# A change to a kernel

A Trainium2 kernel in raw Bass. Each change is traced through the code before it is run; then its result is given, and at the end why.

## The inputs

From the reference program:

~~~python
kernel_name = 'mk_decoder_postln_d4_seqx_r4_d8b339'
~~~

The reference program's inputs, by name, type and shape:

~~~text
x: float32 [2, 1024, 256]
ctx_1024: float32 [2, 77, 256]
mask_BxSxS2_ik1: int32 [2, 1024, 77]
mask_BxSxS2_if1: int32 [2, 1024, 77]
L0_attn_Wq: float32 [256, 256]
L0_attn_bq: float32 [256]
L0_attn_Wdown: float32 [256, 64]
L0_attn_bdown: float32 [64]
L0_attn_Wup: float32 [64, 512]
L0_attn_bup: float32 [512]
L0_attn_Wout: float32 [256, 256]
L0_attn_bout: float32 [256]
L0_xattn_Wq: float32 [256, 256]
L0_xattn_bq: float32 [256]
L0_xattn_Wk: float32 [256, 256]
L0_xattn_bk: float32 [256]
L0_xattn_Wv: float32 [256, 256]
L0_xattn_bv: float32 [256]
L0_xattn_Wo: float32 [256, 256]
L0_xattn_bo: float32 [256]
L0_ffn_w_gate: float32 [1024, 256]
L0_ffn_w_up: float32 [1024, 256]
L0_ffn_w_down: float32 [256, 1024]
L1_attn_wq: float32 [256, 256]
L1_attn_w_down: float32 [256, 128]
L1_attn_wk_up: float32 [128, 256]
L1_attn_wv_up: float32 [128, 256]
L1_attn_wo: float32 [256, 256]
L1_xattn_hW: float32 [256, 256]
L1_xattn_hb: float32 [256]
L1_xattn_cW: float32 [256, 256]
L1_xattn_cb: float32 [256]
L1_xattn_qW: float32 [256, 256]
L1_xattn_qb: float32 [256]
L1_xattn_kW: float32 [256, 256]
L1_xattn_kb: float32 [256]
L1_xattn_vW: float32 [256, 256]
L1_xattn_vb: float32 [256]
L1_xattn_oW: float32 [256, 256]
L1_xattn_ob: float32 [256]
L1_ffn_wr: float32 [256, 8]
L1_ffn_br: float32 [8]
L1_ffn_w1: float32 [8, 256, 1024]
L1_ffn_b1: float32 [8, 1024]
L1_ffn_w2: float32 [8, 1024, 256]
L1_ffn_b2: float32 [8, 256]
L2_attn_Wq: float32 [1024, 256]
L2_attn_Wk: float32 [1024, 256]
L2_attn_Wv: float32 [1024, 256]
L2_attn_Wo: float32 [256, 1024]
L2_attn_Wg: float32 [1024, 256]
L2_attn_Wog: float32 [1024, 256]
L2_attn_Wd: float32 [16, 256]
L2_attn_bd: float32 [16]
L2_attn_norm_w: float32 [1024]
L2_xattn_Wq: float32 [256, 256]
L2_xattn_bq: float32 [256]
L2_ffn_Wr: float32 [256, 8]
L2_ffn_W1: float32 [8, 256, 1024]
L2_ffn_W2: float32 [8, 1024, 256]
L3_attn_Wq: float32 [1024, 256]
L3_attn_Wk: float32 [1024, 256]
L3_attn_Wv: float32 [1024, 256]
L3_attn_Wo: float32 [256, 1024]
L3_attn_bo: float32 [256]
L3_xattn_Wq: float32 [256, 256]
L3_xattn_bq: float32 [256]
L3_xattn_Wk: float32 [256, 256]
L3_xattn_bk: float32 [256]
L3_xattn_Wv: float32 [256, 256]
L3_xattn_bv: float32 [256]
L3_xattn_Wo: float32 [256, 256]
L3_xattn_bo: float32 [256]
L3_ffn_w1: float32 [1024, 256]
L3_ffn_b1: float32 [1024]
L3_ffn_w2: float32 [256, 1024]
L3_ffn_b2: float32 [256]
~~~

## The kernel

This version passes the check below. Parts that the changes do not touch are left out, as marked.

~~~python
from contextlib import ExitStack
import numpy as np
import concourse.bass as bass
from concourse import mybir
F32 = mybir.dt.float32
BF16 = mybir.dt.bfloat16
I32 = mybir.dt.int32
ALU = mybir.AluOpType
ACT = mybir.ActivationFunctionType
X_AXIS = mybir.AxisListType.X
P = 128
B, T, D = 2, 1024, 256
N = B * T
KT = D // P
CW = 512
NCH = N // CW
S2 = 77
H = 16
DH = D // H
G = 4
NG = H // G
TT = T // P
MASKED = -1.0e30
class Mem:
    def __init__(self, nc, name):
        self.nc, self.name, self.ctx, self.sems = nc, name, ExitStack(), []
    def __enter__(self):
        return self
    def __exit__(self, *a):
        self.ctx.__exit__(*a)
        if self.sems and a[0] is None:
            self.nc.clear_and_free_semaphores(self.sems)
            self.nc.all_engine_barrier()
    def sb(self, name, shape, dt=F32):
        return self.ctx.enter_context(self.nc.sbuf_tensor(f"{self.name}_{name}", shape, dt))
    def ps(self, name, shape, dt=F32):
        return self.ctx.enter_context(self.nc.psum_tensor(f"{self.name}_{name}", shape, dt))
    def sem(self, name):
        self.sems.append(self.nc.alloc_semaphore(f"{self.name}_{name}"))
        return self.sems[-1]
def over(ap, n):
    return ap.unsqueeze(1).broadcast_to([ap.shape[0], n, ap.shape[1]])
# ... lines 43 to 46 left out
        self.nc, self.A = nc, A
        sb = nc.alloc_sbuf_tensor
        self.xT = sb("xT", [P, KT, N], F32)
        self.yT = sb("yT", [P, KT, N], F32)
        self.ident = sb("ident", [P, P], F32)
# ... lines 52 to 57 left out
        self.loaded = nc.alloc_semaphore("core_loaded")
# ... lines 59 to 63 left out
    A = core.A
    with nc.Block() as block:
        @block.sync
        def _(sp):
            sp.dma_start(core.xT[:], A["xT"]).then_inc(core.loaded, 16)
            sp.dma_start(core.ident[:], A["ident"]).then_inc(core.loaded, 16)
            sp.wait_ge(core.loaded, 32)
        @block.vector
        def _(dve):
            nc.vector.memset(core.mean_w[:], 1.0 / D).then_inc(core.ones_set, 1)
            nc.vector.memset(core.eps[:], 1e-5).then_inc(core.ones_set, 1)
            nc.vector.memset(core.one[:], 1.0).then_inc(core.ones_set, 1)
            dve.wait_ge(core.ones_set, 3)
def layernorm_stage(nc, core):
# ... lines 78 to 80 left out
    yT, xT = core.yT, core.xT
    PAIR = 2
# ... lines 83 to 85 left out
        sq = m.sb("sq", [P, PAIR, KT, CW])
        root = m.sb("root", [P, PAIR, CW])
        rstd = m.sb("rstd", [P, PAIR, CW])
        block = m.ctx.enter_context(nc.Block())
# ... lines 90 to 106 left out
        def _(act):
            with act.Fori(0, NCH // PAIR) as i:
                for u in range(PAIR):
                    act.wait_ge(s["centred"], base + i * PAIR + u + 1)
                    act.wait_ge(s["var_summed"], base + i * PAIR)
                    nc.scalar.activation(sq[:, u, :, :], yT[:, :, bass.ds(i * PAIR * CW + u * CW, CW)],
                                         ACT.Square).then_inc(s["squared"], 1)
                for u in range(PAIR):
                    act.wait_ge(s["var_summed"], base + i * PAIR + u + 1)
                    act.wait_ge(s["rstd"], base + i * PAIR)
                    nc.scalar.activation(root[:, u, :], var[:, u, :], ACT.Sqrt,
                                         bias=core.eps[:]).then_inc(s["root"], 1)
# ... lines 119 to 138 left out
        def _(sp):
            sp.dma_start(core.A["out"], core.xT[:]).then_inc(stored, 16)
            sp.wait_ge(stored, 16)
def paged_attention_stage(nc, core):
    A = core.A
    xT, yT = core.xT, core.yT
    name = "L1_attn"
    NI = B * NG
# ... lines 147 to 157 left out
    parts_dram = [nc.dram_tensor(f"{name}_{n}_parts", (NP3, NI, G * DH, T), BF16, kind="Internal").ap() for n in "qk"]
# ... lines 159 to 161 left out
    with ExitStack() as both:
        v_all = both.enter_context(nc.sbuf_tensor(f"{name}_v_all", [P, NI, TT, P], F32))
        with Mem(nc, name + "_qkv") as m:
# ... lines 165 to 175 left out
            Y = [m.ps(f"Y{n}", [P, 2, 2, CW]) for n in range(2)]
            loaded, unit_mm, lat_ready, v_copied = m.sem("loaded"), m.sem("unit_mm"), m.sem("lat_ready"), m.sem("v_copied")
# ... lines 178 to 186 left out
            def _(sp):
                for dst, src in ((wdown, "wdown"), (wq, "wq"), (wv, "wv"), (wk, "wk"), (cos, "cos"), (sin, "sin")):
                    sp.dma_start(dst[:], A[f"{name}_{src}"]).then_inc(loaded, 16)
                with sp.Fori(0, B) as b:
                    for r in range(NR):
                        sp.wait_ge(part_done[2], b * NR + r + 1)
                        for g in range(2):
                            dst = parts_dram[r // 2][:, bass.ds(b * NG + r % 2 * 2 + g, 1), :, :]
                            sp.dma_start(dst.rearrange("c i p t -> p (c i) t"),
                                         parts[g * G * DH:(g + 1) * G * DH, r % 2, :, :]).then_inc(stored[r % 2], 16)
                for par in range(2):
                    sp.wait_ge(stored[par], 16 * B * NR)
# ... lines 199 to 234 left out
            def _(act):
                act.wait_ge(v_set, 1)
                with act.Fori(0, B) as b:
# ... lines 238 to 246 left out
                    for g in range(NG):
                        src = Y[0][:].rearrange("p a b (t h d) -> p (a b t) h d", t=2, d=DH)[:, :, g * G:(g + 1) * G, :]
                        dst = v_all[:, bass.ds(b * NG + g, 1), :, :].rearrange("p o t (j e) -> p (o t) j e", e=32)[:, :, :, 0:DH]
# ... lines 250 to 271 left out
            def _(pool):
                nc.gpsimd.memset(v_all[:], 0.0).then_inc(v_cleared, 1)
                pool.wait_ge(v_cleared, 1)
                nc.gpsimd.memset(v_all[:].rearrange("p i t (j e) -> p (i t j) e", e=32)[:, :, DH:DH + 1], 1.0).then_inc(v_set, 1)
                with pool.Fori(0, B) as b:
                    for r in range(NR):
                        pool.wait_ge(part_done[0], b * NR + r + 1)
                        nc.gpsimd.tensor_tensor(rest[:, r % 2, :], full[:, r % 2, :], parts[:, r % 2, 0, :],
                                                ALU.subtract).then_inc(rest_done, 1)
                        pool.wait_ge(part_done[1], b * NR + r + 1)
                        nc.gpsimd.tensor_tensor(parts[:, r % 2, 2, :], rest[:, r % 2, :], parts[:, r % 2, 1, :],
                                                ALU.subtract).then_inc(part_done[2], 1)
        with Mem(nc, name) as m:
# ... lines 285 to 298 left out
            inv = m.sb("inv", [P, G * T // P])
# ... lines 300 to 304 left out
            Tp = m.ps("T", [P, P])
# ... lines 306 to 328 left out
            def _(sp):
                sp.dma_start(wout[:], A[f"{name}_wout"]).then_inc(static_loaded, 16)
                sp.dma_start(page_f[:], A["page_row"][0:1, :]).then_inc(static_loaded, 16)
                def load(it, par):
                    for stack, which in ((Q, 0), (K, 1)):
                        for n, part in enumerate(PARTS[which]):
                            src = parts_dram[which][part:part + 1, bass.ds(it, 1), :, :].rearrange("c i (j d) t -> (c i d) j t", d=DH)
# ... lines 336 to 470 left out
            def _(dve):
# ... lines 472 to 515 left out
                for b in range(B):
                    for mt in range(KT):
                        cols = slice(b * T, (b + 1) * T)
# ... lines 519 to 536 left out
def head_mixing_stage(nc, core):
    A = core.A
    xT, yT = core.xT, core.yT
    LAT = 64
    U = 4
    NI = N // P // U
    SCALE = float(DH) ** -0.5
    with Mem(nc, "L0_attn") as m:
# ... lines 545 to 575 left out
            m.sem(n) for n in ("loaded", "staged", "q_mm", "lat_ready", "kv_mm", "biased", "turned_c", "turned_s", "rotated",
                               "prod_done", "sc_done", "max_done", "centred", "exp_done", "den_done", "den_inv", "pv_prod",
                               "pv_sum", "o_ready", "oT_mm", "oT_ready", "out_mm", "added")]
        block = m.ctx.enter_context(nc.Block())
# ... lines 580 to 583 left out
        def _(sp):
            for dst, src in STATIC:
                sp.dma_start(dst[:], A[f"L0_attn_{src}"]).then_inc(loaded, 16)
# ... lines 587 to 666 left out
        def _(dve):
            dve.wait_ge(loaded, ALL)
            def bias(n, u):
# ... lines 670 to 675 left out
                kv, bkv = [t.rearrange("p (h r d) -> p h r d", h=H, r=2) for t in (kv_ps[p][:], bup[:])]
# ... lines 677 to 706 left out
            def add(n, u):
                cols = bass.ds(n * P, P)
# ... lines 709 to 724 left out
def context_attention_stage(nc, core, name, pre, masked, add_q, out_proj):
    A = core.A
    xT, yT = core.xT, core.yT
    NI = T // CW
# ... lines 729 to 731 left out
    with Mem(nc, name) as m:
# ... lines 733 to 736 left out
        kT = m.sb("kT", [P, KT, B * S2])
        v = m.sb("v", [S2, B, D])
        hT = m.sb("hT", [P, B, KT, CW]) if pre else None
        qT = m.sb("qT", [P, B, KT, CW])
# ... lines 741 to 754 left out
            m.sem(n) for n in ("loaded", "ctx_mm", "ctx_ready", "kv_mm", "k_ready", "v_ready", "keep_set", "fill_set", "h_mm",
                               "h_ready", "q_mm", "q_ready", "s_mm", "kept", "filled", "max_done", "centred", "exp_done",
                               "den_done", "den_inv", "p_ready", "p_turned", "pT_ready", "o_mm", "o_ready", "out_mm", "added")]
        block = m.ctx.enter_context(nc.Block())
        ALL = 16 * (len(names) + 1 + masked)
        @block.sync
        def _(sp):
            sp.dma_start(ctxT[:], A["ctxT"]).then_inc(loaded, 16)
            for n in names:
                sp.dma_start(wt[n][:], A[f"{name}_{n}"]).then_inc(loaded, 16)
            if masked:
                sp.dma_start(mask_i[:], A[f"{name}_mask"]).then_inc(loaded, 16)
# ... lines 767 to 858 left out
        def _(dve):
# ... lines 860 to 867 left out
            with dve.Fori(0, NI) as i:
                for u in range(B):
# ... lines 870 to 873 left out
                    src = sp3
                    if masked:
# ... lines 876 to 879 left out
                        src = s[:, u, :, :]
# ... lines 881 to 895 left out
                for u in range(B):
                    cols = bass.ds(i * CW + u * T, CW)
# ... lines 898 to 906 left out
def masked_heads_stage(nc, core):
    A = core.A
    xT, yT = core.xT, core.yT
# ... lines 910 to 914 left out
    with Mem(nc, name) as m:
# ... lines 916 to 921 left out
        wo = m.sb("ow", [P, NG, D])
# ... lines 923 to 927 left out
        kT = m.sb("kT", [P, NG, B * S2])
        v = m.sb("v", [S2, B, R * 32])
        qT = m.sb("qT", [P, 2, NG, P])
# ... lines 931 to 944 left out
        block = m.ctx.enter_context(nc.Block())
# ... lines 946 to 948 left out
        def _(sp):
            sp.dma_start(ctxT[:], A["ctxT"]).then_inc(loaded, 16)
            for dst, src in STATIC:
                sp.dma_start(dst[:], A[f"{name}_{src}"]).then_inc(loaded, 16)
        @block.tensor
        def _(pe):
# ... lines 955 to 966 left out
            def front(n, b, i):
                cols = bass.ds(i * P + b * T, P)
# ... lines 969 to 1039 left out
        def _(dve):
# ... lines 1041 to 1071 left out
            def add(n, b, i):
                cols = bass.ds(i * P + b * T, P)
# ... lines 1074 to 1097 left out
def bit_ffn_stage(nc, core):
    A = core.A
    xT, yT = core.xT, core.yT
    F = 1024
    FT = F // P
    NT = N // P
    with Mem(nc, "L0_ffn") as m:
# ... lines 1105 to 1138 left out
        block = m.ctx.enter_context(nc.Block())
        W = [(wg, "gw"), (wu, "uw"), (wd, "dw")]
        @block.sync
        def _(sp):
            for n, (_, src) in enumerate(W):
                sp.wait_ge(s["w_mult"], n)
                sp.dma_start(w32[:], A[f"L0_ffn_{src}"]).then_inc(s["w_loaded"], 16)
# ... lines 1146 to 1239 left out
        def _(dve):
# ... lines 1241 to 1296 left out
            def add(n):
                cols = bass.ds(n * P, P)
# ... lines 1299 to 1314 left out
def float_ffn_stage(nc, core):
    A = core.A
    xT, yT = core.xT, core.yT
    F = 1024
    FT = F // P
# ... lines 1320 to 1323 left out
    with Mem(nc, "L3_ffn") as m:
# ... lines 1325 to 1331 left out
        wo = m.sb("wo", [P, FT * D])
# ... lines 1333 to 1342 left out
        block = m.ctx.enter_context(nc.Block())
        STATIC = [(w1, "w1"), (b1, "b1"), (w2f, "w2"), (b2, "b2")]
        @block.sync
        def _(sp):
            for dst, src in STATIC:
                sp.dma_start(dst[:], A[f"L3_ffn_{src}"]).then_inc(s["loaded"], 16)
# ... lines 1349 to 1368 left out
        def _(act):
            act.wait_ge(s["loaded"], 16 * len(STATIC))
            with act.Fori(0, NCH) as i:
                for f in range(NF):
                    act.wait_ge(s["h_mm"], i * NF + f + 1)
                    act.wait_ge(s["hq_done"], i * NF + f - 1) if f >= 2 else act.wait_ge(s["hq_done"], i * NF)
                    for r in range(2):
                        last = nc.scalar.activation(h[:, f % 2, r * CW:(r + 1) * CW], h_ps[f % 2][:, r, :], ACT.Relu,
                                                    bias=b1[:, 2 * f + r:2 * f + r + 1])
                    last.then_inc(s["relu_done"], 1)
        @block.vector
        def _(dve):
# ... lines 1381 to 1404 left out
            with dve.Fori(0, NCH) as i:
# ... lines 1406 to 1413 left out
                cols = bass.ds(i * CW, CW)
# ... lines 1415 to 1429 left out
        for kt in range(KT):
# ... lines 1431 to 1439 left out
def experts_stage(nc, core, name, func):
    A = core.A
    xT, yT = core.xT, core.yT
    F = 1024
    FT = F // P
    NF = FT // 2
    with Mem(nc, name) as m:
# ... lines 1447 to 1459 left out
        w_loaded = [s["w_loaded0"], s["w_loaded1"]]
        block = m.ctx.enter_context(nc.Block())
        STEPS = NCH
        @block.sync
        def _(sp):
            sp.dma_start(b1[:], A[f"{name}_b1"]).then_inc(s["bias_loaded"], 16)
            sp.dma_start(b2[:], A[f"{name}_b2"]).then_inc(s["bias_loaded"], 16)
            for ep in range(E_ // 2):
                for u in range(2):
                    e = ep * 2 + u
                    if ep:
                        sp.wait_ge(s["added"], (e - 1) * STEPS)
                    sp.dma_start(w1[u][:], A[f"{name}_w1"][e]).then_inc(w_loaded[u], 16)
                    sp.dma_start(w2[u][:], A[f"{name}_w2"][e]).then_inc(w_loaded[u], 16)
                    sp.dma_start(gate[u][:], core.gates[e:e + 1, :].broadcast_to([P, N])).then_inc(w_loaded[u], 16)
# ... lines 1475 to 1504 left out
        def _(act):
            act.wait_ge(s["bias_loaded"], 32)
            with act.Fori(0, E_ // 2) as ep:
                for u in range(2):
# ... lines 1509 to 1511 left out
                    with act.Fori(0, NCH // 2) as ch:
                        for cc in range(2):
                            n = ep * (2 * STEPS) + u * STEPS + ch * 2 + cc
                            act.wait_ge(s["y_mm"], n)
# ... lines 1516 to 1522 left out
        def _(dve):
            nc.vector.tensor_copy(yT[:], xT[:]).then_inc(s["copied"], 1)
            dve.wait_ge(s["copied"], 1)
            dve.wait_ge(s["bias_loaded"], 32)
            with dve.Fori(0, E_ // 2) as ep:
                for u in range(2):
                    e = ep * 2 + u
                    dve.wait_ge(s["gated"], ep * (4 * STEPS) + 2 * STEPS * u)
                    nc.vector.tensor_copy(bias2[u][:], b2[:, bass.ds(e, 1), :].rearrange("p o k -> p (o k)")).then_inc(s["bias2_set"], 1)
                    with dve.Fori(0, NCH // 2) as ch:
                        for cc in range(2):
                            n = ep * (2 * STEPS) + u * STEPS + ch * 2 + cc
                            cols = bass.ds(ch * (2 * CW) + cc * CW, CW)
                            dve.wait_ge(s["bias2_set"], e + 1)
                            dve.wait_ge(w_loaded[u], ep * 48 + 48)
                            dve.wait_ge(s["y_mm"], n + 1)
                            dve.wait_ge(s["added"], n)
                            for mt in range(KT):
                                nc.vector.scalar_tensor_tensor(t[:, mt, :], y_ps[cc][:, mt, :], bias2[u][:, mt:mt + 1],
                                                               gate[u][:, cols], ALU.add, ALU.mult).then_inc(s["gated"], 1)
                            dve.wait_ge(s["gated"], 2 * n + 2)
                            nc.vector.tensor_tensor(yT[:, :, cols], yT[:, :, cols], t[:], ALU.add).then_inc(s["added"], 1)
def top1_router_stage(nc, core):
    A = core.A
    with Mem(nc, "L1_router") as m:
# ... lines 1548 to 1557 left out
        loaded, r_mm, r_step, hot_ready, g_mm, g_ready, stored = [m.sem(n) for n in (
            "loaded", "r_mm", "r_step", "hot_ready", "g_mm", "g_ready", "stored")]
        block = m.ctx.enter_context(nc.Block())
        @block.sync
        def _(sp):
            sp.dma_start(wr[:], A["L1_ffn_wr"]).then_inc(loaded, 16)
            sp.dma_start(br[:], A["L1_ffn_br"]).then_inc(loaded, 16)
            sp.dma_start(first[:], A["first"]).then_inc(loaded, 16)
            sp.wait_ge(g_ready, 1)
            sp.dma_start(core.gates, gT[:]).then_inc(stored, 16)
            sp.wait_ge(stored, 16)
        @block.tensor
        def _(pe):
            pe.wait_ge(loaded, 48)
            router_scores(nc, pe, core, wr, r_ps, r_mm)
            pe.wait_ge(hot_ready, 1)
            for n in range(NT):
                mm = nc.tensor.transpose(g_ps[:, n * P:(n + 1) * P], hot[:, n, :], core.ident[:])
            mm.then_inc(g_mm, 1)
        @block.vector
        def _(dve):
            steps = [0]
            def step(ins):
                steps[0] += 1
                ins.then_inc(r_step, 1)
                dve.wait_ge(r_step, steps[0])
            dve.wait_ge(loaded, 48)
            dve.wait_ge(r_mm, 1)
            step(nc.vector.tensor_tensor(sc[:], r_ps[:].rearrange("p (n e) -> p n e", e=E_), over(br[:], NT), ALU.add))
            first_greatest(nc, step, sc[:], first[:], mx[:], tmp[:], hot[:])
            nc.vector.memset(tmp[:], 0.0).then_inc(hot_ready, 1)
            dve.wait_ge(g_mm, 1)
            nc.vector.tensor_copy(gT[:], g_ps[:]).then_inc(g_ready, 1)
SHIFTS = [26, 22, 18, 14, 10, 6, 2, 0]
def top2_router_stage(nc, core):
    A = core.A
    CAP = N * 2 * 5 // 4 // E_
    with Mem(nc, "L2_router") as m:
# ... lines 1596 to 1598 left out
        same = m.sb("same", [P, P])
# ... lines 1600 to 1617 left out
        loaded, r_mm, r_step, g_ready, g_mm, gT_ready, rep_mm, counted, c_mm, kept, stored, exp_in, exp_done = [m.sem(n) for n in (
            "loaded", "r_mm", "r_step", "g_ready", "g_mm", "gT_ready", "rep_mm", "counted", "c_mm", "kept", "stored", "exp_in", "exp_done")]
        block = m.ctx.enter_context(nc.Block())
        STATIC = [(wr, "L2_ffn_wr"), (first, "first"), (sel, "sel16"), (same, "same16"), (digits, "digits")]
        @block.sync
        def _(sp):
            for dst, src in STATIC:
                sp.dma_start(dst[:], A[src]).then_inc(loaded, 16)
            sp.wait_ge(kept, 1)
            sp.dma_start(core.gates, g[0:P:16, :]).then_inc(stored, 16)
            sp.wait_ge(stored, 16)
        @block.tensor
        def _(pe):
            pe.wait_ge(loaded, 16 * len(STATIC))
            router_scores(nc, pe, core, wr, r_ps, r_mm)
            pe.wait_ge(g_ready, 1)
            for n in range(NT):
                mm = nc.tensor.transpose(g_ps[0:E_, n * P:(n + 1) * P], p2[:, n, :], core.ident[:])
            mm.then_inc(g_mm, 1)
            pe.wait_ge(gT_ready, 1)
            for c in range(NCH):
                mm = nc.tensor.matmul(g_ps[:, c * CW:(c + 1) * CW], sel[:], gT[:, c * CW:(c + 1) * CW], start=True, stop=True)
            mm.then_inc(rep_mm, 1)
            for d in range(len(SHIFTS)):
                pe.wait_ge(counted, d + 1)
                nc.tensor.matmul(c_ps[:, 0:1], same[:], enough[:], start=True, stop=True).then_inc(c_mm, 1)
        @block.scalar
        def _(act):
            act.wait_ge(exp_in, 1)
            nc.scalar.activation(pr[:], pr[:], ACT.Exp).then_inc(exp_done, 1)
        @block.vector
        def _(dve):
            steps = [0]
            def step(ins):
                steps[0] += 1
                ins.then_inc(r_step, 1)
# ... lines 1654 to 1701 left out
HL = 16
DL = 64
NP = HL * DL // P
CH = T // P
def decay_stage(nc, core):
    A = core.A
    with Mem(nc, "decay") as m:
        wd = m.sb("wd", [P, KT, HL])
        bd = m.sb("bd", [HL, 1])
        ones = m.sb("ones", [HL, P])
# ... lines 1712 to 1715 left out
        loaded, z_mm, step_, abs_done, log_done, summed, stored, t_mm, tok_ready = [m.sem(n) for n in (
            "loaded", "z_mm", "step", "abs_done", "log_done", "summed", "stored", "t_mm", "tok_ready")]
        block = m.ctx.enter_context(nc.Block())
        @block.sync
        def _(sp):
            sp.dma_start(wd[:], A["L2_attn_wd"]).then_inc(loaded, 16)
            sp.dma_start(bd[:], A["L2_attn_bd"]).then_inc(loaded, 16)
            sp.wait_ge(summed, NT)
            sp.dma_start(core.decays, z[:]).then_inc(stored, 16)
            sp.wait_ge(stored, 16)
        @block.tensor
        def _(pe):
            pe.wait_ge(loaded, 32)
            for c in range(NCH):
                for kt in range(KT):
                    mm = nc.tensor.matmul(z_ps[:, c * CW:(c + 1) * CW], wd[:, kt, :], core.xT[:, kt, c * CW:(c + 1) * CW],
                                          start=kt == 0, stop=kt == KT - 1)
            mm.then_inc(z_mm, 1)
            for n in range(NT):
                pe.wait_ge(summed, n + 1)
                mm = nc.tensor.transpose(t_ps[:, n * HL:(n + 1) * HL], z[:, n * P:(n + 1) * P], core.ident[0:HL, 0:HL])
            mm.then_inc(t_mm, 1)
        @block.scalar
        def _(act):
            act.wait_ge(step_, 2)
            nc.scalar.activation(az[:], z[:], ACT.Abs).then_inc(abs_done, 1)
            act.wait_ge(abs_done, 1)
            nc.scalar.activation(az[:], az[:], ACT.Exp, scale=-1.0).then_inc(abs_done, 1)
            act.wait_ge(abs_done, 2)
            nc.scalar.activation(az[:], az[:], ACT.Ln, bias=core.one[0:HL, :]).then_inc(log_done, 1)
        @block.vector
        def _(dve):
            nc.vector.memset(ones[:], 1.0).then_inc(step_, 1)
# ... lines 1749 to 1762 left out
def linear_attention_stage(nc, core, name, decay):
    A = core.A
    xT, yT = core.xT, core.yT
    NW = 5 if decay else 3
    with Mem(nc, name) as m:
        w = m.sb("w", [P, KT, NW, P])
        wo = m.sb("wo", [P, D])
        extra = m.sb("extra", [P, max(NP, KT)])
        bd_mask = m.sb("bd_mask", [P, P])
        tri = m.sb("tri", [P, P])
        xb = m.sb("xb", [P, KT, T])
        qT = m.sb("qT", [P, T])
        kT = m.sb("kT", [P, T])
        kd = m.sb("kd", [P, CH, P])
        vh = [m.sb(f"v{j}", [P, CH, P]) for j in range(2)]
        va = m.sb("va", [P, CH, P])
        kv = m.sb("kv", [P, CH, P])
        st = m.sb("st", [P, CH, P])
        pj = [m.sb(f"p{j}", [P, CH, P]) for j in range(2)]
        z = m.sb("z", [P, T])
        acc = m.sb("acc", [P, KT, T])
        X = [m.ps(f"X{n}", [P, CH, P]) for n in range(4)]
        if decay:
# ... lines 1786 to 1790 left out
            sq = m.sb("sq", [P, T])
            ssum = m.sb("ssum", [P, T])
            eps = m.sb("eps", [P, 1])
        else:
            gate = m.sb("gate", [P, T])
            nrm = m.sb("nrm", [P, 2])
            inv = m.sb("inv", [P, 2])
# ... lines 1798 to 1803 left out
        loaded, w_loaded, d_loaded = m.sem("loaded"), m.sem("w_loaded"), m.sem("d_loaded")
        pe_done, act_done, dve_done = m.sem("products"), m.sem("activated"), m.sem("vectored")
        set_, batch_in, batch_out, final, cleared = m.sem("set"), m.sem("batch_in"), m.sem("batch_out"), m.sem("final"), m.sem("cleared")
        block = m.ctx.enter_context(nc.Block())
# ... lines 1808 to 1813 left out
        def after(eng, sem, steps, it, what):
            eng.wait_ge(sem, it * len(steps) + steps.index(what) + 1)
        def before(eng, sem, steps, it):
            eng.wait_ge(sem, it * len(steps))
        @block.sync
        def _(sp):
            sp.dma_start(extra[:], A[f"{name}_extra"]).then_inc(loaded, 16)
            sp.dma_start(bd_mask[:], A["same64"]).then_inc(loaded, 16)
            sp.dma_start(tri[:], A["tri_add" if decay else "tri_mul"]).then_inc(loaded, 16)
            if not decay:
                sp.dma_start(count_[:], A["chunk_count"]).then_inc(loaded, 16)
            with sp.Fori(0, B) as b:
                with sp.Fori(0, NP) as hp:
                    it = b * NP + hp
                    before(sp, dve_done, DVE_STEPS, it)
                    sp.dma_start(w[:].rearrange("p k r n -> p (k r n)"),
                                 A[f"{name}_w"][bass.ds(hp, 1), :, :].rearrange("o p n -> p (o n)")).then_inc(w_loaded, 16)
                    sp.dma_start(wo[:], A[f"{name}_wo"][bass.ds(hp, 1), :, :].rearrange("o p n -> p (o n)")).then_inc(w_loaded, 16)
                    if decay:
                        for j in range(2):
                            row = core.decays[bass.ds(hp * 2 + j, 1), bass.ds(b * T, T)]
                            sp.dma_start(flat(bc[j]), row.broadcast_to([P, T])).then_inc(d_loaded, 16)
                            sp.dma_start(bp[DL * j:DL * j + DL, :], row.broadcast_to([DL, T])).then_inc(d_loaded, 16)
        @block.tensor
        def _(pe):
            pe.wait_ge(set_, 1)
            pe.wait_ge(loaded, 16 * (3 if decay else 4))
            with pe.Fori(0, B) as b:
                with pe.Fori(0, NP) as hp:
                    it = b * NP + hp
                    def on(sem, steps):
                        return lambda what: after(pe, sem, steps, it, what)
                    act_, dve_ = on(act_done, ACT_STEPS), on(dve_done, DVE_STEPS)
                    def project(dst, r):
                        for c in range(T // CW):
                            for kt in range(KT):
                                mm = nc.tensor.matmul(flat(dst)[:, c * CW:(c + 1) * CW], w[:, kt, r, :], xb[:, kt, c * CW:(c + 1) * CW],
                                                      start=kt == 0, stop=kt == KT - 1)
                        mm.then_inc(pe_done, 1)
# ... lines 1853 to 1860 left out
                    pe.wait_ge(w_loaded, it * 32 + 32)
# ... lines 1862 to 1924 left out
        def _(act):
            act.wait_ge(set_, 1)
            if decay:
                act.wait_ge(loaded, 16 * 3)
            with act.Fori(0, B) as b:
                pe_steps_b = b * NP * len(PE_STEPS)
                act.wait_ge(pe_done, pe_steps_b)
                nc.scalar.copy(xb[:], xT[:, :, bass.ds(b * T, T)]).then_inc(batch_in, 1)
                with act.Fori(0, NP) as hp:
# ... lines 1934 to 1936 left out
                    def does(ins):
                        ins.then_inc(act_done, 1)
# ... lines 1939 to 1969 left out
                if decay:
                    before(act, dve_done, DVE_STEPS, b * NP + NP)
                    nc.scalar.activation(ssum[:], ssum[:], ACT.Sqrt, bias=eps[:], scale=float(D) / (HL * DL)).then_inc(batch_out, 1)
        @block.vector
        def _(dve):
# ... lines 1975 to 1985 left out
            V.memset(st[:], 0.0).then_inc(set_, 1)
            dve.wait_ge(set_, 1)
            dve.wait_ge(loaded, 16 * (3 if decay else 4))
            FINAL = 3 if decay else 2
            with dve.Fori(0, B) as b:
# ... lines 1991 to 1994 left out
                with dve.Fori(0, NP) as hp:
# ... lines 1996 to 2000 left out
                    def does(what, ins):
                        assert DVE_STEPS[len(done)] == what, (what, DVE_STEPS[len(done)])
                        done.append(what)
                        ins.then_inc(dve_done, 1)
# ... lines 2005 to 2034 left out
                        does("qs", V.tensor_scalar(qT[:], qT[:], inv[:, 0:1], None, ALU.mult))
# ... lines 2036 to 2044 left out
                        does("kd", V.tensor_copy(kd[:], X[1][:]))
# ... lines 2046 to 2049 left out
                    does("kv", V.tensor_tensor(kv[:], X[1][:], over(bd_mask[:], CH), ALU.mult))
                    own("kv")
                    for c in range(1, CH):
                        if c > 1:
                            dve.wait_ge(set_, it * (CH - 2) + c)
                        scale = bp[:, c * P - 1:c * P] if decay else 1.0
                        last = V.scalar_tensor_tensor(st[:, c, :], st[:, c - 1, :], scale, kv[:, c - 1, :], ALU.mult, ALU.add)
                        if c < CH - 1:
                            last.then_inc(set_, 1)
                    does("st", last)
                    if decay:
                        act_("og")
                        act_("sq")
                        does("z", V.scalar_tensor_tensor(z[:], flat(X[0]), nw[:], gate[:], ALU.mult, ALU.mult))
                        pe_("ss")
                        does("ss", V.tensor_tensor(ssum[:], ssum[:], flat(X[2]), ALU.add))
                    else:
                        pe_("vs")
                        does("vpre", V.tensor_tensor_scan(vpre[:, 1:CH], core.one[:].broadcast_to([P, CH - 1]), X[3][:, 0, 0:CH - 1], 0.0,
# ... lines 2069 to 2071 left out
                        does("num", V.tensor_tensor(kd[:], X[0][:], along(vpre[:], P), ALU.add))
                        pe_("den")
                        does("den", V.tensor_tensor(kv[:], X[2][:], along(count_[:], P), ALU.add))
                        own("den")
                        does("inv_den", V.reciprocal(kv[:], kv[:]))
                        own("inv_den")
                        does("z", V.tensor_tensor(z[:].rearrange("p (c n) -> p c n", n=P), kd[:], kv[:], ALU.mult))
                    for mt in range(KT):
                        pe_(f"y{mt}")
                        does(f"y{mt}", V.tensor_tensor(acc[:, mt, :], acc[:, mt, :], flat(X[1 if mt == 0 else 3]), ALU.add))
                    assert len(done) == len(DVE_STEPS)
                before(dve, dve_done, DVE_STEPS, b * NP + NP)
                cols = bass.ds(b * T, T)
                if decay:
                    dve.wait_ge(batch_out, b + 1)
                    V.reciprocal(ssum[:], ssum[:]).then_inc(final, 1)
                    dve.wait_ge(final, FINAL * b + 1)
                    V.tensor_tensor(acc[:], acc[:], over(ssum[:], KT), ALU.mult).then_inc(final, 1)
                    dve.wait_ge(final, FINAL * b + 2)
                    V.tensor_tensor(yT[:, :, cols], acc[:], xT[:, :, cols], ALU.add).then_inc(final, 1)
                else:
                    for mt in range(KT):
                        V.scalar_tensor_tensor(yT[:, mt, cols], acc[:, mt, :], extra[:, mt:mt + 1], xT[:, mt, cols],
                                               ALU.add, ALU.add).then_inc(final, 1)
def gated_linear_attention_stage(nc, core):
# ... lines 2097 to 2103 stand in the diff
    cross = context_attention_stage
    sublayers = [
        lambda: head_mixing_stage(nc, core),
        lambda: masked_heads_stage(nc, core),
        lambda: bit_ffn_stage(nc, core),
        lambda: paged_attention_stage(nc, core),
        lambda: cross(nc, core, "L1_xattn", pre=True, masked=False, add_q=True, out_proj=True),
        lambda: top1_experts_stage(nc, core),
        lambda: gated_linear_attention_stage(nc, core),
        lambda: cross(nc, core, "L2_xattn", pre=False, masked=False, add_q=False, out_proj=False),
        lambda: top2_experts_stage(nc, core),
# ... lines 2115 to 2132 left out
def _rope_tables(pairs, first):
    inv = (1.0 / np.float32(10000.0) ** (np.arange(0, DH, 2, dtype=np.float32) / DH)).astype(np.float32)
    ang = (np.arange(T, dtype=np.float32)[:, None] * inv[None, :]).astype(np.float32)
    cos = np.cos(ang).T[pairs]
    sin = np.sin(ang).T[pairs] * np.where(first, -1.0, 1.0)[:, None].astype(np.float32)
# ... lines 2138 to 2142 left out
def host_arrays(i):
    f = np.float32
    a = {}
    a["xT"] = np.ascontiguousarray(i["x"].reshape(N, KT, P).transpose(2, 1, 0))
    a["ident"] = np.eye(P, dtype=f)
    p = np.arange(P)
# ... lines 2149 to 2155 left out
    both = lambda w: np.stack([w, w[:, swap]], 1)
# ... lines 2157 to 2163 left out
def more_arrays(i, a):
    f = np.float32
    p_ = np.arange(P)
# ... lines 2167 to 2169 left out
    inv = (1.0 / np.float32(10000.0) ** (np.arange(0, DH, 2, dtype=f) / DH)).astype(f)
# ... lines 2171 to 2209 left out
    a["L3_ffn_w2"], a["L3_ffn_b2"] = _tiles(i["L3_ffn_w2"].T).reshape(P, -1), _cols(i["L3_ffn_b2"])
    a["first"] = bc((E_ - np.arange(E_)).astype(f))
    a["sel16"] = (np.arange(E_)[:, None] == p_ // 16).astype(f)
    a["same16"] = (p_[:, None] // 16 == p_ // 16).astype(f)
    j = p_ % 16
    a["digits"] = np.stack([j << sh for sh in SHIFTS[:-1]] + [np.where(j < 4, j, 0x40000000)], 1).astype(np.int32)
    a["L1_ffn_wr"], a["L1_ffn_br"] = _tiles(i["L1_ffn_wr"]), bc(i["L1_ffn_br"])
    a["L2_ffn_wr"] = _tiles(i["L2_ffn_Wr"])
    for l, w1, w2 in (("L1_ffn_", "w1", "w2"), ("L2_ffn_", "W1", "W2")):
        a[l + "w1"] = np.stack([_tiles(w) for w in i[l + w1]])
        a[l + "w2"] = np.stack([_tiles(w) for w in i[l + w2]])
    a["L1_ffn_b1"] = np.ascontiguousarray(i["L1_ffn_b1"].reshape(E_, F_ // P, P).transpose(2, 0, 1))
# ... lines 2222 to 2227 stand in the diff
    a["L2_attn_wd"], a["L2_attn_bd"] = _tiles(i["L2_attn_Wd"].T), i["L2_attn_bd"][:, None]
    for l, ws in (("L2_attn_", ("Wq", "Wk", "Wv", "Wg", "Wog")), ("L3_attn_", ("Wq", "Wk", "Wv"))):
        w = np.stack([i[l + n].T.reshape(KT, P, NP, P) for n in ws], 3)
        a[l + "w"] = np.ascontiguousarray(w.transpose(2, 1, 0, 3, 4)).reshape(NP, P, -1)
        a[l + "wo"] = np.ascontiguousarray(i[l + "Wo"].T).reshape(NP, P, D)
    a["L2_attn_extra"] = _cols(i["L2_attn_norm_w"])
    a["L3_attn_extra"] = np.concatenate([_cols(i["L3_attn_bo"]), np.zeros((P, NP - KT), f)], 1)
def kernel(**inputs):
    import concourse.bacc as bacc
    from concourse.bass_utils import run_bass_kernel_spmd as run
    arrays = {f"in_{k}": np.ascontiguousarray(v) for k, v in host_arrays({k: np.asarray(v) for k, v in inputs.items()}).items()}
    nc = bacc.Bacc("TRN2", target_bir_lowering=False, num_devices=1)
    A = {k[3:]: nc.dram_tensor(k, v.shape, mybir.dt.from_np(v.dtype), kind="ExternalInput").ap() for k, v in arrays.items()}
# ... lines 2241 to 2244 left out
~~~

## The check

Each version is built for the chip and then run in the instruction-level simulator with its race detector on. The run must end, and the outputs must be finite and agree with the reference within bounds. A version can fail by a data race, a semaphore race, a deadlock, NaN or inf, wrong values, a read of memory that it has not written, or a refusal by the build. The simulator fills memory that was never written with NaN and refuses most reads of bytes that still belong to an earlier tile.

## Change 1, to the kernel above

~~~diff
--- before.py
+++ after.py
@@ -2097,7 +2097,283 @@
     decay_stage(nc, core)
     linear_attention_stage(nc, core, "L2_attn", True)
 def first_order_attention_stage(nc, core):
-    linear_attention_stage(nc, core, "L3_attn", False)
+    A = core.A
+    xT, yT = core.xT, core.yT
+    name = "L3_attn"
+    NI = B * NP
+    VW = P + 2
+    HC = CH // 2
+    with Mem(nc, name) as m:
+        w = [m.sb(f"w{n}", [P, KT, 3, P]) for n in range(2)]
+        wo = m.sb("wo", [P, NP, D])
+        extra = m.sb("extra", [P, max(NP, KT)])
+        same = m.sb("same", [P, VW])
+        tri = m.sb("tri", [P, P])
+        ones = m.sb("ones", [P, P])
+        qT, kT, qsq, ksq = m.sb("qT", [P, T]), m.sb("kT", [P, T]), m.sb("qsq", [P, T]), m.sb("ksq", [P, T])
+        nrm, inv = m.sb("nrm", [P, 2]), m.sb("inv", [P, 2])
+        qs = [m.sb(f"qs{n}", [P, T]) for n in range(2)]
+        kz = [m.sb(f"kz{n}", [P, 2, T]) for n in range(2)]
+        kd = [m.sb(f"kd{n}", [P, CH, P]) for n in range(2)]
+        va = [m.sb(f"va{n}", [P, CH, VW]) for n in range(2)]
+        vh = [[m.sb(f"vh{n}_{j}", [P, CH, VW]) for j in range(2)] for n in range(2)]
+        vacc = [m.sb(f"vacc{n}", [P, CH, VW]) for n in range(2)]
+        kv = m.sb("kv", [P, CH, VW])
+        st = m.sb("st", [P, CH, VW])
+        pj = [m.sb(f"p{j}", [P, CH, P]) for j in range(2)]
+        rd = m.sb("rd", [P, CH, 2])
+        ztok = m.sb("ztok", [P, CH, P])
+        z = m.sb("z", [P, NP, T])
+        X = [m.ps(f"X{n}", [P, 2 * CW]) for n in range(4)]
+        chunks = lambda x: x[:].rearrange("p (c n) -> p c n", n=P)
+        halves = lambda x: x[:].rearrange("p (c n) -> p c n", n=2 * P)
+        JOBS = [("q", 1, 0), ("kv0", 0, 1), ("zt", -1, 2), ("k", 1, 3), ("kv1", 0, 0), ("s0", 0, 1), ("v", 1, 2),
+                ("s1", 0, 3), ("qn", 1, 0), ("kt", 1, 1), ("o0", 0, 2), ("kn", 1, 3), ("o1", 0, 1)]
+        mm = {n: m.sem(f"{n}_mm") for n, _, _ in JOBS}
+        read = {n: m.sem(f"{n}_read") for n, _, _ in JOBS}
+        loaded, set_, w_loaded = m.sem("loaded"), m.sem("set"), [m.sem("w0_loaded"), m.sem("w1_loaded")]
+        k_copied, q_squared = m.sem("k_copied"), m.sem("q_squared")
+        rooted, inverted, q_scaled, stated = m.sem("rooted"), m.sem("inverted"), m.sem("q_scaled"), m.sem("stated")
+        scale_mul, rd_ready, v_summed, y_mm, y_added, st_step = m.sem("scale_mul"), m.sem("rd_ready"), m.sem("v_summed"), m.sem("y_mm"), m.sem("y_added"), m.sem("st_step")
+        block = m.ctx.enter_context(nc.Block())
+        def turns(eng, turn):
+            def at(n):
+                turn(n, n // 2, n % 2, min((n + 1) // NP, B - 1), n + 1 < NI, 0 <= n < NI, n >= 1)
+            for b in range(B):
+                for n in ((-1, 0, 1) if b == 0 else (b * NP, b * NP + 1)):
+                    at(n)
+                with eng.Fori(b * (NP // 2) + 1, (b + 1) * (NP // 2) - 1) as i:
+                    for u in range(2):
+                        turn(i * 2 + u, i, u, b, True, True, True)
+                for n in (NP - 2, NP - 1):
+                    at(b * NP + n)
+            at(NI)
+        def past(eng, sem, n):
+            if not (isinstance(n, int) and n <= 0):
+                eng.wait_ge(sem, n)
+        @block.sync
+        def _(sp):
+            for dst, src in ((extra[:], f"{name}_extra"), (same[:], "same64v"), (tri[:], "tri_mul"), (wo[:], f"{name}_wo")):
+                sp.dma_start(dst, A[src].rearrange("h p n -> p h n") if src.endswith("wo") else A[src]).then_inc(loaded, 16)
+            def weights(par, hp):
+                sp.dma_start(w[par][:].rearrange("p k r n -> p (k r n)"),
+                             A[f"{name}_w"][bass.ds(hp, 1), :, :].rearrange("o p n -> p (o n)")).then_inc(w_loaded[par], 16)
+            weights(0, 0)
+            weights(1, 1)
+            for b in range(B):
+                with sp.Fori(0, NP // 2 - 1) as i:
+                    for u in range(2):
+                        sp.wait_ge(mm["v"], i * 2 + b * NP + u + 1)
+                        weights(u, i * 2 + u + 2)
+                if b < B - 1:
+                    for u in range(2):
+                        sp.wait_ge(mm["v"], (b + 1) * NP - 1 + u)
+                        weights(u, u)
+        @block.tensor
+        def _(pe):
+            past(pe, loaded, 64)
+            past(pe, set_, 1)
+            def turn(n, half, par, b, has_next, has_this, has_last):
+                def project(x, r):
+                    for c in range(T // CW):
+                        for kt in range(KT):
+                            ins = nc.tensor.matmul(x[:, c * CW:(c + 1) * CW], w[1 - par][:, kt, r, :],
+                                                   xT[:, kt, b * T + c * CW:b * T + (c + 1) * CW], start=kt == 0, stop=kt == KT - 1)
+                    return ins
+                def norms(x, sq):
+                    for c in range(T // CW):
+                        ins = nc.tensor.matmul(x[:, c * CW:(c + 1) * CW], same[:, 0:P], sq[:, c * CW:(c + 1) * CW], start=True, stop=True)
+                    return ins
+                for at, (job, lead, xn) in enumerate(JOBS):
+                    if not (has_next if lead == 1 else has_this if lead == 0 else has_last):
+                        continue
+                    x = X[xn]
+                    before = [k for k in range(len(JOBS)) if JOBS[k][2] == xn]
+                    prev = before[before.index(at) - 1]
+                    pn = n + JOBS[prev][1] + (0 if prev < at else -1)
+                    past(pe, read[JOBS[prev][0]], pn + 1 if not isinstance(pn, int) else min(max(pn + 1, 0), NI))
+                    if job == "q":
+                        pe.wait_ge(w_loaded[1 - par], (half + par) * 16 + 16)
+                        ins = project(x, 0)
+                    elif job == "k":
+                        ins = project(x, 1)
+                    elif job == "v":
+                        for c in range(CH):
+                            for kt in range(KT):
+                                ins = nc.tensor.matmul(chunks(x)[:, c, :], xT[:, kt, b * T + c * P:b * T + (c + 1) * P], w[1 - par][:, kt, 2, :],
+                                                       start=kt == 0, stop=kt == KT - 1)
+                    elif job == "kt":
+                        pe.wait_ge(k_copied, n + 2)
+                        for c in range(CH):
+                            ins = nc.tensor.transpose(chunks(x)[:, c, :], kT[:, c * P:(c + 1) * P], core.ident[:])
+                    elif job == "qn":
+                        pe.wait_ge(q_squared, n + 2)
+                        ins = norms(x, qsq)
+                    elif job == "kn":
+                        pe.wait_ge(read["k"], n + 2)
+                        ins = norms(x, ksq)
+                    elif job in ("kv0", "kv1"):
+                        pe.wait_ge(read["kt"], n + 1)
+                        pe.wait_ge(read["v"], n + 1)
+                        for c in range(HC):
+                            cc = HC * int(job[2]) + c
+                            ins = nc.tensor.matmul(halves(x)[:, c, 0:VW], kd[par][:, cc, :], va[par][:, cc, :], start=True, stop=True)
+                    elif job in ("s0", "s1"):
+                        pe.wait_ge(q_scaled, n + 1)
+                        for c in range(CH):
+                            ins = nc.tensor.matmul(chunks(x)[:, c, :], kz[par][:, int(job[1]), c * P:(c + 1) * P], qs[par][:, c * P:(c + 1) * P],
+                                                   start=True, stop=True)
+                    elif job in ("o0", "o1"):
+                        pe.wait_ge(stated, n + 1)
+                        pe.wait_ge(read["s1"], n + 1)
+                        pe.wait_ge(v_summed, (n + 1) * (CH - 1))
+                        for c in range(HC):
+                            cc, out = HC * int(job[1]) + c, halves(x)[:, c, 0:VW]
+                            if cc:
+                                nc.tensor.matmul(out, qs[par][:, cc * P:(cc + 1) * P], st[:, cc, :], start=True, stop=False)
+                                nc.tensor.matmul(out, ones[:], vacc[par][:, cc, :], start=False, stop=False)
+                            for j in range(2):
+                                ins = nc.tensor.matmul(out, pj[j][:, cc, :], vh[par][j][:, cc, :], start=cc == 0 and j == 0, stop=j == 1)
+                    else:
+                        pe.wait_ge(read["o1"], n)
+                        for c in range(CH):
+                            ins = nc.tensor.transpose(chunks(x)[:, c, :], ztok[:, c, :], core.ident[:])
+                    ins.then_inc(mm[job], 1)
+                if isinstance(n, int) and n in (NP, NI):
+                    pe.wait_ge(read["zt"], n)
+                    bb = n // NP - 1
+                    for job, _, xn in JOBS:
+                        if xn in (0, 2) and (job, bb) != ("zt", 0):
+                            past(pe, read[job], min(n + dict((a, l) for a, l, _ in JOBS)[job] + 1, NI))
+                    for mt, xn in ((0, 0), (1, 2)):
+                        for c in range(T // CW):
+                            for hp in range(NP):
+                                ins = nc.tensor.matmul(X[xn][:, c * CW:(c + 1) * CW], wo[:, hp, mt * P:(mt + 1) * P], z[:, hp, c * CW:(c + 1) * CW],
+                                                       start=hp == 0, stop=hp == NP - 1)
+                        ins.then_inc(y_mm, 1)
+                    pe.wait_ge(y_added, KT * (bb + 1))
+            turns(pe, turn)
+        @block.scalar
+        def _(act):
+            past(act, set_, 1)
+            def turn(n, half, par, b, has_next, has_this, has_last):
+                o = 1 - par
+                if has_next:
+                    act.wait_ge(mm["q"], n + 2)
+                    past(act, q_scaled, n + 1)
+                    nc.scalar.copy(qT[:], X[0][:]).then_inc(read["q"], 1)
+                    past(act, mm["qn"], n + 1)
+                    act.wait_ge(read["q"], n + 2)
+                    nc.scalar.activation(qsq[:], qT[:], ACT.Square).then_inc(q_squared, 1)
+                if has_last:
+                    act.wait_ge(mm["zt"], n)
+                    if isinstance(n, int) and n > NP:
+                        act.wait_ge(y_mm, KT)
+                    hp = (n - 1) % NP if isinstance(n, int) else n - 1 - b * NP
+                    nc.scalar.copy(z[:, bass.ds(hp, 1), :].rearrange("p o n -> p (o n)"), X[2][:]).then_inc(read["zt"], 1)
+                if has_next:
+                    act.wait_ge(mm["k"], n + 2)
+                    past(act, mm["kt"], n + 1)
+                    nc.scalar.copy(kT[:], X[3][:]).then_inc(k_copied, 1)
+                    past(act, mm["s1"], n)
+                    nc.scalar.copy(kz[o][0:DL, 0, :], X[3][0:DL, :])
+                    nc.scalar.copy(kz[o][DL:P, 1, :], X[3][DL:P, :])
+                    past(act, mm["kn"], n + 1)
+                    nc.scalar.activation(ksq[:], X[3][:], ACT.Square).then_inc(read["k"], 1)
+                    act.wait_ge(mm["v"], n + 2)
+                    past(act, mm["o1"], n)
+                    nc.scalar.copy(vh[o][0][:, :, 0:DL], chunks(X[2])[:, :, 0:DL])
+                    nc.scalar.copy(vh[o][1][:, :, DL:P], chunks(X[2])[:, :, DL:P])
+                    past(act, v_summed, n * (CH - 1))
+                    nc.scalar.copy(va[o][:, :, 0:P], chunks(X[2])).then_inc(read["v"], 1)
+                    act.wait_ge(mm["kt"], n + 2)
+                    nc.scalar.copy(kd[o][:], chunks(X[1])).then_inc(read["kt"], 1)
+                    act.wait_ge(read["kn"], n + 2)
+                    act.wait_ge(read["qn"], n + 2)
+                    nc.scalar.activation(nrm[:], nrm[:], ACT.Sqrt).then_inc(rooted, 1)
+            turns(act, turn)
+        @block.vector
+        def _(dve):
+            V = nc.vector
+            V.memset(ones[:], 1.0)
+            V.memset(st[:], 0.0)
+            for n in range(2):
+                V.memset(kz[n][:], 0.0)
+                V.memset(va[n][:, :, P:VW], 1.0)
+                for j in range(2):
+                    V.memset(vh[n][j][:, :, 0:P], 0.0)
+                    V.memset(vh[n][j][:, :, P + j:P + j + 1], 1.0)
+                    V.memset(vh[n][j][:, :, P + 1 - j:VW - j], 0.0)
+            V.memset(rd[:], 0.0).then_inc(set_, 1)
+            dve.wait_ge(set_, 1)
+            dve.wait_ge(loaded, 64)
+            def output(n, half, x):
+                cs = slice(half * HC, (half + 1) * HC)
+                dve.wait_ge(mm[f"o{half}"], n + 1)
+                V.reciprocal(rd[:, cs, :], halves(x)[:, :, P:VW]).then_inc(rd_ready, 1)
+                dve.wait_ge(rd_ready, n * 2 + half + 1)
+                past(dve, mm["zt"], n)
+                V.tensor_tensor(ztok[:, cs, :].rearrange("p c (j d) -> p c j d", d=DL),
+                                halves(x)[:, :, 0:P].rearrange("p c (j d) -> p c j d", d=DL),
+                                rd[:, cs, :].unsqueeze(3).broadcast_to([P, HC, 2, DL]), ALU.mult).then_inc(read[f"o{half}"], 1)
+            def turn(n, half, par, b, has_next, has_this, has_last):
+                o = 1 - par
+                if has_this:
+                    for h, x in ((0, X[1]), (1, X[0])):
+                        dve.wait_ge(mm[f"kv{h}"], n + 1)
+                        V.tensor_tensor(kv[:, h * HC:(h + 1) * HC, :], halves(x)[:, :, 0:VW], over(same[:], HC),
+                                        ALU.mult).then_inc(read[f"kv{h}"], 1)
+                    past(dve, mm["o1"], n)
+                    for c in range(1, CH):
+                        if c == 1:
+                            dve.wait_ge(read["kv1"], n + 1)
+                        else:
+                            dve.wait_ge(st_step, n * (CH - 2) + c - 1)
+                        ins = V.tensor_tensor(st[:, c, :], st[:, c - 1, :], kv[:, c - 1, :], ALU.add)
+                        ins.then_inc(st_step if c < CH - 1 else stated, 1)
+                    for j, x in ((0, X[1]), (1, X[3])):
+                        dve.wait_ge(mm[f"s{j}"], n + 1)
+                        V.scalar_tensor_tensor(pj[j][:], chunks(x), 1.0, over(tri[:], CH), ALU.add, ALU.mult).then_inc(read[f"s{j}"], 1)
+                if has_next:
+                    dve.wait_ge(mm["qn"], n + 2)
+                    V.tensor_reduce(nrm[:, 0:1], X[0][:], X_AXIS, ALU.max).then_inc(read["qn"], 1)
+                if has_this:
+                    output(n, 0, X[2])
+                if has_next:
+                    dve.wait_ge(mm["kn"], n + 2)
+                    V.tensor_reduce(nrm[:, 1:2], X[3][:], X_AXIS, ALU.max).then_inc(read["kn"], 1)
+                if has_this:
+                    output(n, 1, X[1])
+                if has_next:
+                    dve.wait_ge(rooted, n + 2)
+                    V.reciprocal(inv[:], nrm[:]).then_inc(inverted, 1)
+                    dve.wait_ge(inverted, n + 2)
+                    past(dve, mm["o1"], n)
+                    V.tensor_scalar(qs[o][:], qT[:], inv[:, 0:1], inv[:, 1:2], ALU.mult, ALU.mult).then_inc(q_scaled, 1)
+                if isinstance(n, int) and n in (NP, NI):
+                    bb = n // NP - 1
+                    for mt, x in ((0, X[0]), (1, X[2])):
+                        cols = slice(bb * T, (bb + 1) * T)
+                        dve.wait_ge(y_mm, bb * KT + mt + 1)
+                        V.scalar_tensor_tensor(yT[:, mt, cols], x[:], extra[:, mt:mt + 1], xT[:, mt, cols],
+                                               ALU.add, ALU.add).then_inc(y_added, 1)
+            turns(dve, turn)
+        @block.gpsimd
+        def _(pool):
+            pool.wait_ge(set_, 1)
+            for n in range(2):
+                nc.gpsimd.memset(vacc[n][:], 0.0).then_inc(scale_mul, 1)
+            pool.wait_ge(scale_mul, 2)
+            def turn(n, half, par, b, has_next, has_this, has_last):
+                if has_next:
+                    o = 1 - par
+                    pool.wait_ge(read["v"], n + 2)
+                    past(pool, mm["o1"], n)
+                    for c in range(1, CH):
+                        if c > 1:
+                            pool.wait_ge(v_summed, (n + 1) * (CH - 1) + c - 1)
+                        nc.gpsimd.tensor_tensor(vacc[o][:, c, :], vacc[o][:, c - 1, :], va[o][:, c - 1, :], ALU.add).then_inc(v_summed, 1)
+            turns(pool, turn)
 def build(nc, A, first=0, last=11):
     core = Core(nc, A)
     load_stage(nc, core)
@@ -2222,6 +2498,7 @@
     a["L1_ffn_b2"] = np.ascontiguousarray(i["L1_ffn_b2"].reshape(E_, KT, P).transpose(2, 0, 1))
     a["L2_ffn_b1"], a["L2_ffn_b2"] = np.zeros_like(a["L1_ffn_b1"]), np.zeros_like(a["L1_ffn_b2"])
     a["same64"] = (p_[:, None] // DL == p_ // DL).astype(f)
+    a["same64v"] = np.concatenate([a["same64"], (p_[:, None] // DL == np.arange(2)).astype(f)], 1)
     a["tri_mul"] = (p_[:, None] <= p_).astype(f)
     a["tri_add"] = np.where(p_[:, None] <= p_, 0, MASKED).astype(f)
     a["chunk_count"] = bc((np.arange(CH) * P).astype(f))
~~~

### Trace

1. Diff hunks.
 - The body of `first_order_attention_stage` is replaced by a software-pipelined stage: two-deep `w`, `qs`, `kz`, `kd`, `va`, `vh`, `vacc`; single `qT`, `kT`, `nrm`, `ztok`, `z`; four PSUM tiles `X[0..3]`.
 - `JOBS` fixes which X tile each of thirteen products uses; `mm[job]` and `read[job]` count them.
 - `turns` drives PE, ACT, DVE and Pool; SP loads weights.
 - `host_arrays` gains `same64v`, shape [128, 130].

2. Sizes. NP = 16·64/128 = 8, NI = 16, CH = 8, HC = 4, VW = 130. Each X is 1024 fp32, 4 KiB, two banks; four fill the eight banks. `halves` gives 256-float strides, so a 130-column output stays in one bank. The new SBUF buffers come to roughly 148 KiB, plus about 33 KiB for `xT`, `yT` and `ident`, well under the 208 KiB usable.

3. Accumulation flags. In `o0`, each chunk opens with `start=True` and finishes before the next chunk of that bank opens. The Trainium skill's PSUM page says the first-matmul flag clears bits, not data, so finished neighbours survive. `cc == 0` has no state product and starts on `j == 0`. This closes.

4. Algebra. `kz[par][:, j]` holds only head j's rows, so s[m, n] is per head; `(s + 1) * tri` keeps m ≤ n. `vh[j]` carries head j's columns and a one at column P+j. `st` is the masked prefix of k·v, and `ones` times `vacc` gives the prefix of v and the count. Numerator and denominator share one product; `rd` has shape [128, 8, 2]. The layout agrees with `wo` and `z`.

5. Turns. b=0 gives -1, 0, 1, then `Fori(1, 3)` gives 2..5, then 6, 7. b=1 gives 8, 9, then 10..13, then 14, 15; last is 16. `has_next` is false at 15 and 16; `has_this` is false at -1 and 16.

6. Weights. Turn -1: `(half + par) * 16 + 16` = 16 on `w_loaded[0]`; turn 0: 16 on `w_loaded[1]`; turn 1: 32 on `w_loaded[0]`. SP reloads slot 0 for item 2 after `mm["v"]` reaches 1. Item 8 waits for 7 and item 9 for 8. Only one load per semaphore is in flight, so the counts are unambiguous.

7. Buffer reuse in a middle turn, n = 4. ACT rewrites `qT` after `q_scaled` ≥ 5, `kz` after `mm["s1"]` ≥ 4, `vh` after `mm["o1"]` ≥ 4, and `va` after `v_summed` ≥ 28, item 3's last add. DVE rewrites `st` and `pj` after `mm["o1"]` ≥ 4 and `ztok` after `mm["zt"]` ≥ 4. Pool's prefix waits at 35 + c - 1, its own earlier adds. `nrm` is rewritten after `rooted` was met one turn before. All close.

8. PSUM reuse, middle turn. X2 is used in the order zt (n-1), v (n+1), o0 (n). `v` has prev = zt: pn = n-1, wait `read["zt"]` ≥ n. `o0` has prev = v: wait `read["v"]` ≥ n+2. X0, X1 and X3 chain alike. The chain relies on every job in the ring running.

9. First turns, with jobs missing. At -1, qn follows q on X0; it waits `q_squared`, behind `read["q"]`. kn on X3 waits `read["k"]`. At 0, kv0 follows kt on X1 and waits `read["kt"]` ≥ 1. At 0, v follows v on X2; kv0 already waited `read["v"]` ≥ 1 on PE. These close.

10. Last turns, same question. At n = 15 q, k, v, qn, kt and kn are skipped.
 - kv1 on X0 follows qn of item 15. Its named wait is `read["q"]` ≥ 16, already met. The earlier zt waits `read["o0"]` ≥ 15, which DVE increments after the qn reduction; DVE is strict FIFO, so it is ordered.
 - s1 on X3 follows kn of item 15; kv0 waited `read["o1"]` ≥ 15, after that reduction on DVE. Ordered.
 - o1 on X1 follows s0; `read["s1"]` ≥ 16 comes after s0's read on DVE. Ordered.

11. o0 at n = 15 on X2. The preceding writer is zt, in this same turn, transposing item 14's `ztok` into X2 and raising `mm["zt"]` to 15. Its reader is ACT: `nc.scalar.copy(z[...], X[2][:]).then_inc(read["zt"], 1)`, which raises `read["zt"]` to 15. Does o0 wait for that? prev is index 6, v: pn = 16, and `min(max(pn + 1, 0), NI)` = 16, so the wait is `read["v"]` ≥ 16. That was reached in turn 14. The job that would have waited `read["zt"]` is v, skipped here.

12. Indirect orders for step 11. o0 also waits `stated` ≥ 16, `read["s1"]` ≥ 16 and `v_summed` ≥ 112. The first two come from DVE in turn 15, whose waits are `mm["kv0"]`, `mm["kv1"]`, `mm["o1"]`, its own counts, and `mm["s0"]`, `mm["s1"]`; none is an ACT increment from turn 15. `v_summed` of 112 is Pool's turn 14. `q_scaled` ≥ 16 in s0 depends on `rooted` from turn 14. ACT does only the zt copy in turn 15, and PE waits for `read["zt"]` next at turn 16. Thus the ACT read of X2's four KiB and the PE write of `halves(x)[:, c, 0:VW]` are unordered. Elapsed time through kv1, s0 and s1 probably lets ACT finish, but no semaphore says so. The skill's PSUM page describes simultaneous access of two engines to one bank and quadrant as a collision, with no arbitration.

13. Remaining places. y at n = 8: zt read ≥ 8, X0 and X2 jobs clamped to 10, 9, 10, 10, 9, all issued before; the zt term is covered. ACT's `z` overwrite at n = 9 waits `y_mm` ≥ 2. At 16, zt waits `read["o0"]` ≥ 16 and y waits reads of 16. No cyclic wait appears: DVE handles s0, s1, qn, o0, kn, o1 in PE's issue order. GpSimd touches only SBUF, and each DVE instruction has at most one PSUM input.

14. Weighing. Values look right and nothing hangs. The one open access is X2 in turn 15, zt's ACT read against o0's PE write, missing on every schedule as an ordering though perhaps harmless in time. A detector that follows semaphores should report it.

Verdict before the run: it fails with a data race (chance of passing: 12 in 100).

### Result

The version failed with a data race.

~~~text
PsumBankConflict: PSUM bank conflict (core 0): PE WRITE(L3_attn_X2) and the earlier Activation READ(L3_attn_X2) both use PSUM bank 4, partitions 0-31, and nothing orders them: the earlier instruction is Activation instruction #1492 and engine PE is only synchronized with Activation instructions through #1491.
Prior Instruction I-12715 : ACT TensorCopy wait:S[L3_attn_y_mm]>=2 out=[dt.float32@L3_attn_z_set+6144:[[8192, 128], [1, 1024]]] in=[dt.float32@L3_attn_X2_set:[[1024, 128], [1, 1024]]]  update:S[L3_attn_zt_read]++1
Current Instruction I-12246 :  PE Matmult wait:S[L3_attn_v_summed]>=112 out=[dt.float32@L3_attn_X2_set:[[1024, 128], [1, 130]]] in=[dt.float32@L3_attn_vh1_0_set:[[1040, 128], [1, 130]], dt.float32@L3_attn_p0_set:[[1024, 128], [1, 128]]] start_tensor_calc=True stop_tensor_calc=False tile_size=(128, 128) tile_position=(0, 0) 
~~~

## Trying a fix

Steps 11 and 12 of the trace found it: ACT #1492 copies `X2` to `z` (offset 6144, item 14), while PE writes 130 columns of `o0`, after `v_summed` >= 112. The repair supplies `read["zt"]` >= 15 where `v` is skipped. Step 10's three other reuses are ordered through DVE.

~~~diff
--- before.py
+++ after.py
@@ -2225,4 +2225,6 @@
                                                    start=True, stop=True)
                     elif job in ("o0", "o1"):
+                        if not has_next:
+                            pe.wait_ge(read["zt"], n)
                         pe.wait_ge(stated, n + 1)
                         pe.wait_ge(read["s1"], n + 1)
~~~

Only turn 15 has `has_this` without `has_next`, so the new wait is `read["zt"]` >= 15 before `o0` writes `X2`. ACT raises it after `mm["zt"]` >= 15 and `y_mm` >= 2, both issued earlier on PE, so no cycle arises. The wait before `o1` is already met. No space or count changes. What remains is a fault hidden in the tail of turn 15 or in turn 16, or wrong values; the `y` waits there look complete. Chance of passing: 88 in 100.

The patched version passed the check.

The pass confirms that `read["zt"]` ≥ 15 was the missing order; the patched version was not run on a chip. It cures the fault: `o0` now starts after ACT's copy out of `X2`. Only the overlap of that copy with `o0` in turn 15 is given up; the second wait, at `o1`, adds nothing. The ring still names skipped jobs for `kv1`, `s1`, `o0` and `o1` in turn 15. The new wait covers `o0`, and the other three are ordered through DVE; computing the predecessor from jobs that run would name the right reader for all four.

## Why change 1 failed

The rule comes from the Trainium skill's PSUM page: two engines that use one bank and quadrant need an ordering. Before the change each sublayer iteration ran every step; in the pipelined ring the order against zt's reader stood on waits that need the next item's jobs: `v` waits for `read["zt"]`, and `kt`, `s1` and `o0` itself wait for `k_copied`, `read["k"]` and `read["v"]`, which ACT raises after the zt copy. Turn 15 skips `v` and `kt`, and `s1` and `o0` wait on `read["k"]` and `read["v"]` only for counts of 16, already reached in turn 14, so nothing is left of that order.

On a chip nothing orders the two either. The skill says such an overlap raises an error and mostly corrupts the read. Whether they overlap in time there was not run.

The trace in hindsight. The forecast of the trace was right. Step 11 decided it and holds; step 12 closed the indirect routes, and holds too. The result settles the doubt in step 14 whether the detector would report it. Step 12's "probably lets ACT finish" remains a guess about time, not run. Of step 10's three orders, left to DVE's program order, those of kv1 and s1 come before o0 on PE and drew no report in the failing run; o1 comes after o0, so only the patched version's run reached it, and it passed there. No second fault appeared.

To carry over. When a software pipeline skips jobs in its last turns, recompute for each remaining job on a shared PSUM tile who really used it last, and check that the waits that still run order it after that reader, either by name or through another engine's program order. A wait that names a skipped job's reader does not by itself give that order.
